# A change to a kernel

A Trainium2 kernel in raw Bass. Each change is traced through the code before it is run; then its result is given, and at the end why.

## The inputs

From the reference program:

~~~python
kernel_name = 'mk_seq_postln_d1_jaxref_r4_f91004'
_drawn_inputs = setup_inputs
def setup_inputs(seed: int=0):
    np.random.seed(seed)
    _w = jnp.asarray
    def _L0_attn_setup():
        import jax, jax.numpy as jnp
        import numpy as np
        B_SZ, L, D, N, R = (2, 512, 512, 128, 128)
        key = jax.random.key(seed)
        ks = jax.random.split(key, 8)
        s = lambda k, shape: jax.random.normal(k, shape, jnp.float32) * 0.02
        return {'x': jax.random.normal(ks[0], (B_SZ, L, D), jnp.float32), 'norm_w': jnp.ones((D,), jnp.float32), 'select_proj_w': s(ks[1], (D, D)), 'select_proj_b': jnp.zeros((D,), jnp.float32), 'select_gate': jnp.ones((D,), jnp.float32), 'x_proj_w': s(ks[2], (R + 2 * N, D)), 'dt_proj_w': s(ks[3], (D, R)), 'dt_proj_b': jnp.zeros((D,), jnp.float32), 'A_log': s(ks[4], (D, N)), 'D_param': jnp.ones((D,), jnp.float32), 'out_proj_w': s(ks[5], (D, D))}
    _L0_attn_in = _L0_attn_setup()
    def _L0_ffn_setup():
        import jax, jax.numpy as jnp
        import numpy as np
        DIM_IN = 512
        DIM_HIDDEN = 2048
        key = jax.random.key(seed)
        k_x, k_g, k_u, k_d = jax.random.split(key, 4)
        s_in = 1.0 / np.sqrt(DIM_IN)
        s_hid = 1.0 / np.sqrt(DIM_HIDDEN)
        x = jax.random.normal(k_x, (4, 512, DIM_IN), dtype=jnp.float32)
        w_gate = jax.random.uniform(k_g, (DIM_HIDDEN, DIM_IN), jnp.float32, -s_in, s_in)
        w_up = jax.random.uniform(k_u, (DIM_HIDDEN, DIM_IN), jnp.float32, -s_in, s_in)
        w_down = jax.random.uniform(k_d, (DIM_IN, DIM_HIDDEN), jnp.float32, -s_hid, s_hid)
        return {'x': x, 'w_gate': w_gate, 'w_up': w_up, 'w_down': w_down}
    _L0_ffn_in = _L0_ffn_setup()
    _d = {'L0_attn_x': _L0_attn_in['x'], 'L0_attn_norm_w': _L0_attn_in['norm_w'], 'L0_attn_select_proj_w': _L0_attn_in['select_proj_w'], 'L0_attn_select_proj_b': _L0_attn_in['select_proj_b'], 'L0_attn_select_gate': _L0_attn_in['select_gate'], 'L0_attn_x_proj_w': _L0_attn_in['x_proj_w'], 'L0_attn_dt_proj_w': _L0_attn_in['dt_proj_w'], 'L0_attn_dt_proj_b': _L0_attn_in['dt_proj_b'], 'L0_attn_A_log': _L0_attn_in['A_log'], 'L0_attn_D_param': _L0_attn_in['D_param'], 'L0_attn_out_proj_w': _L0_attn_in['out_proj_w'], 'L0_ffn_w_gate': _L0_ffn_in['w_gate'], 'L0_ffn_w_up': _L0_ffn_in['w_up'], 'L0_ffn_w_down': _L0_ffn_in['w_down']}
    _x0 = _d['L0_attn_x']
    _d['L0_attn_x'] = jax.random.normal(jax.random.fold_in(jax.random.key(seed), 1), (2, 1024, 512), dtype=_x0.dtype)
    del _x0
    return _d
def setup_inputs(seed=0):
    import zlib
    import numpy as np
    out = dict(_drawn_inputs(seed))
    spreads = {'L0_attn_norm_w': (1.0, 0.2),
     'L0_attn_select_proj_b': (0.0, 0.8),
     'L0_attn_select_gate': (1.0, 0.6),
     'L0_attn_dt_proj_b': (0.0, 0.8),
     'L0_attn_D_param': (1.0, 0.2)}
    factors = {'L0_attn_dt_proj_w': 8.0, 'L0_attn_A_log': 38.692}
    for name, (base, spread) in spreads.items():
        noise = np.random.default_rng([zlib.crc32(name.encode()), seed]).standard_normal(out[name].shape)
        drawn = base * np.exp(spread * noise) if base else spread * noise
        out[name] = jnp.asarray(drawn.astype(out[name].dtype))
    for name, factor in factors.items():
        out[name] = (out[name] * factor).astype(out[name].dtype)
    return out
~~~

## The kernel

This version passes the check below. Parts that the changes do not touch are left out, as marked.

~~~python
from contextlib import ExitStack
import concourse.bass as bass
from concourse import mybir
BATCH, SEQ, D, N, R, HID = 2, 1024, 512, 128, 128, 2048
P = 128
KB = D // P
TB = 128
CHUNKS = SEQ // TB
TC = BATCH * TB
TOK = BATCH * SEQ
HB = HID // P
XP = R + 2 * N
NV = 4
G = 4
GP = P // G
BS = 4
PAIR = 2
COLS = BATCH * BS * GP
BLOCKS = SEQ // BS
TILES_P = KB // PAIR * BLOCKS
PER_CHUNK = TB // BS
A_RING = 4
CS = 8
# ... lines 24 to 32 stand in the diff
SLOTS = 2
HB_RING = 4
TILES_14 = 3
TILES_IN_A = 16
def exp_slot(q):
    return max(4 * q - 8 * (A_RING - 1), 2 * (q - 2))
EXP_AT = {exp_slot(q): q for q in range(2, TILES_P)}
P_AT = {exp_slot(q) - (2 if exp_slot(q) > 2 * (q - 2) else 0): q for q in range(2, TILES_P)}
DEXP_AHEAD = 8
EMPTIED_BY = {"ms": "root", "sel": "gate", "xp": "xpc", "dtp": "pre", "ut": "utc", "yt": "ymc", "outp": "ln1",
              "vt": "vtc", "gu": "act", "down": "dnc", "back": "ln2"}
PARTS = {"sel": 2, "outp": 2, "gu": 2, "down": 4}
AHEAD = ("ms", "sel", "xp", "dtp", "ut")
# ... lines 46 to 52 stand in the diff
        yield from [("sel", 2 * j, 3), ("sel", 2 * j + 1, 4), ("gate", j, 1)]
    yield "mask", 0, 1
    yield "mask", 1, 3
    for j in range(2):
        yield "xs", j, 0
# ... lines 58 to 64 stand in the diff
UNITS = CHUNKS + 1
def halves(x):
    return (0, 1) if x < LAST else (x - LAST,)
def stages_behind(x):
    both, ws, wide = x < LAST, halves(x), int(x < LAST - 1)
    ahead = W_RING if both else (TILES_14 if x == LAST else HB)
    if x <= LAST:
        for j in range(ahead):
            yield "tile", j, 0
    for w in ws:
        yield from [("xd", w, 0), ("ya", w, 0)] if w == ws[0] else [("xd*", w, 0), ("ya*", w, 0)]
    for w in ws:
        yield from [("yt", w, 2 + wide), ("ymc", w, 2)]
# ... lines 78 to 84 stand in the diff
    for hb in range(HB):
        yield from [("gu", 2 * hb, first), ("gu", 2 * hb + 1, second), ("act", hb, 1)]
        if hb + ahead < TILES:
            yield "tile", hb + ahead, 0
        if hb % 2:
            yield from [("gm*", hb // 2, 0), ("gp*", hb // 2, 0)]
    yield "rest", 0, 2 * wide
    for m in range(KB):
        for q in range(4):
            yield "down", 4 * m + q, (2 + q % 2 * wide if both else 1)
            if q % 2 and HB + ahead + 2 * m + q // 2 < TILES:
# ... lines 96 to 102 stand in the diff
    if c < LAST:
        threads.append([0, c + 1, list(stages_before())])
    if c == LAST:
        threads.append([2 * SLOTS * GP + 4, LAST, list(stages_behind(LAST))])
    if c > 0:
        x = c - 1 if c < CHUNKS else LAST + 1
        threads.append([0, x, list(stages_behind(x))])
    emptied, taken = 0, {}
    while threads:
        thread = min(threads, key=lambda t: t[0])
        slot, x, stages = thread
        stage, j, gap = stages[0]
        stage, star = stage.rstrip("*"), stage.endswith("*")
        first = stage in EMPTIED_BY and j % PARTS.get(stage, 1) == 0
        if first and slot < emptied:
            thread[0] = emptied
            continue
        if first:
            place = slot
            for s, _, g in stages:
                if s == EMPTIED_BY[stage]:
                    break
                place += g
            emptied = place + 1
        if stage in PIECES:
            group = -(-slot // GROUP)
            columns = 2 * P if stage in ("gm", "gp") and x >= LAST else 4 * P
            while taken.get(group, 0) + columns > 4 * P:
                group += 1
            taken[group] = taken.get(group, 0) + columns
            plan.setdefault(GROUP * group, []).append((stage, x, j))
            thread[0] = thread[0] if star else GROUP * (group + 1)
        else:
# ... lines 136 to 142 left out
def build(nc, xT, x_rows, vecs, d_row, sel_wT, xproj_wT, dt_wT, out_wT, A_log, gu_w, down_w, out_rows):
# ... lines 144 to 146 left out
    ctx = ExitStack()
    with ctx:
        def sb(name, shape):
            return ctx.enter_context(nc.sbuf_tensor(name, shape, f32))
        def ps(name, shape):
            return ctx.enter_context(nc.psum_tensor(name, shape, f32))
# ... lines 153 to 159 stand in the diff
        half = sb("half", [P, 1])
        eps_rms = sb("eps_rms", [P, 1])
        eps_ln = sb("eps_ln", [P, 1])
        vec = sb("vec", [P, NV, KB])
        half_gate = sb("half_gate", [P, KB])
        half_gate_bias = sb("half_gate_bias", [P, KB])
# ... lines 166 to 172 left out
        BCt = [sb(f"BCt{i}", [P, 2, TC]) for i in range(2)]
        dexp = sb("dexp", [P, E_RING, PAIR * BATCH, BS, GP])
        a = sb("a", [P, A_RING, BATCH, BS, D])
        u_bc = sb("u_bc", [P, U_RING, BATCH * D])
# ... lines 177 to 179 left out
        pre = sb("pre", [P, 2, TC])
        t_both = sb("t_both", [P, 2, 2, TC])
        t_exp, t_one = t_both[:, 0, :, :], t_both[:, 1, :, :]
        ut_sb = [t.rearrange("p k t -> p (k t)") for t in (t_exp, t_one)]
        rstd = sb("rstd", [P, TC])
        xp_out = rstd
# ... lines 186 to 192 stand in the diff
        sg = sb("sg", [P, HB_RING, TC])
        up = sb("up", [P, HB_RING, TC])
        w_ring = sb("w_ring", [P, W_RING, WT])
        flat_U = U[:, :, :].rearrange("p k t -> p (k t)")
        flat_sel = w_sel[:, :, :].rearrange("p k m -> p (k m)")
        flat_xp = w_xp[:, :, :].rearrange("p k m -> p (k m)")
# ... lines 199 to 202 left out
        def v(x, w):
            return flat_U[:, D:] if x == LAST else v_all[:, w, :]
        def ymodT(x, w):
            return w_dt[:, :] if x == LAST else ymodT_all[:, w, :]
        def squares(x):
            if x == LAST:
                return pre[:, :, :].rearrange("p k t -> p (k t)")
            return gated_all[:, KB:KB + 2, :, :].rearrange("p b w t -> p (b w t)")
# ... lines 211 to 226 left out
        def tile_of(x, j):
            if x == LAST:
                return tiles_14[j % TILES_14]
            if x > LAST:
                flat = a[:, :, :, :, :].rearrange("p i b t d -> p (i b t d)")
                return flat[:, j % TILES_IN_A * WT:(j % TILES_IN_A + 1) * WT]
            return w_ring[:, (TILES * x + j) % W_RING, :]
        def loaded(x, j):
            if x == LAST:
                return d_w14[j % TILES_14], 16 * (j // TILES_14 + 1)
            if x > LAST:
                return d_w15[j % TILES_IN_A], 16 * (j // TILES_IN_A + 1)
            return d_w[(TILES * x + j) % W_RING], 16 * ((TILES * x + j) // W_RING + 1)
# ... lines 240 to 243 left out
        m_ps = banks[:, G:G + BATCH, :]
# ... lines 245 to 247 left out
        d_vec, d_skips, d_wsel, d_wxp, d_wdt, d_alog, d_wout = (
            sem(s) for s in ("d_vec", "d_skips", "d_wsel", "d_wxp", "d_wdt", "d_alog", "d_wout"))
        d_x, d_us = sem("d_x"), sem("d_us")
        d_out = [sem(f"d_out{i}") for i in range(2)]
        d_xt = [sem(f"d_xt{i}") for i in range(2)]
        d_u = [sem(f"d_u{i}") for i in range(U_RING)]
        d_w = [sem(f"d_w{i}") for i in range(W_RING)]
        d_w14 = [sem(f"d_w14_{i}") for i in range(TILES_14)]
        d_w15 = [sem(f"d_w15_{i}") for i in range(TILES_IN_A)]
# ... lines 257 to 270 stand in the diff
        turns, norms = {}, {}
        for c in range(-1, CHUNKS + 1):
            if c == CHUNKS:
                first_tail = len(turns)
            for slot in sorted(plans[c]):
                for stage, x, j in plans[c][slot]:
# ... lines 277 to 283 left out
        def bank(stage, x, j):
            turn = turns[stage, x, j]
            if turn < first_scan:
                return banks_before[turn % len(banks_before)]
            if turn >= first_tail:
                return banks_behind[(turn - first_tail) % len(banks_behind)]
            return work
        def free(stage, x, j):
            turn = turns[stage, x, j]
            if turn < first_scan:
                return turn - len(banks_before) + 1
            if turn >= first_tail:
                return max(first_tail, turn - len(banks_behind) + 1)
            return turn
        def emptied(stage, x, j):
            return turns[stage, x, j] + 1
        def sync(e):
            e.dma_start(A[:, :, :], A_log.rearrange("(k p) n -> p k n", p=P)).then_inc(d_alog, 16)
            e.dma_start(vec[:, :, :], vecs).then_inc(d_vec, 16)
            e.dma_start(w_sel[:, :, :], sel_wT.rearrange("(k p) m -> p k m", p=P)).then_inc(d_wsel, 16)
            e.dma_start(w_xp[:, :, :], xproj_wT.rearrange("(k p) m -> p k m", p=P)).then_inc(d_wxp, 16)
            e.dma_start(w_dt[:, :], dt_wT).then_inc(d_wdt, 16)
            e.dma_start(w_out[:, :, :], out_wT.rearrange("(k p) m -> p k m", p=P)).then_inc(d_wout, 16)
            e.dma_start(d_skip[:, :], d_row.partition_broadcast(P)).then_inc(d_skips, 16)
            def x_window(x, w):
                if x == LAST:
                    e.wait_ge(s_ut, BATCH * CHUNKS)
# ... lines 311 to 316 stand in the diff
                    e.wait_ge(d_us, 16 * BATCH * (c + 1))
                if t >= U_RING:
                    e.wait_ge(s_h, BATCH * (t - U_RING + 1))
                e.dma_start(u_bc[:, slot, :], u_scratch[t, :, :].rearrange("b d -> (b d)").partition_broadcast(P)
                            ).then_inc(d_u[slot], 16)
                if t % TB == TB - 16:
                    for w in halves(c if c < LAST else LAST + 1):
# ... lines 324 to 329 stand in the diff
            T, both = dt[x % 2], slice(2 * j, 2 * j + 2)
            n = 2 * x + j
            if stage == "xn":
                e.wait_ge(s_rms, x + 1)
                e.wait_ge(s_xw, KB * x + 2 * (j + 1))
                e.tensor_tensor(U[:, both, :], U[:, both, :], rstd[:, :].unsqueeze(1).to_broadcast([P, 2, TC]), ALU.mult
                                ).then_inc(s_xn, 1)
            elif stage == "xs":
                e.wait_ge(s_mask, n + 1)
                e.wait_ge(s_sel, 2 * (x + 1))
                e.tensor_tensor(U[:, both, :], U[:, both, :], T[:, both, :], ALU.mult).then_inc(s_xs, 1)
            elif stage == "c1":
                e.wait_ge(s_soft, 5 * (n + 1))
                e.tensor_tensor(t_exp, t_exp, t_one, ALU.subtract).then_inc(s_c1, 1)
            elif stage == "c2":
                e.wait_ge(s_c1, n + 1)
                e.tensor_tensor(T[:, both, :], T[:, both, :], t_exp, ALU.add).then_inc(s_c2, 1)
# ... lines 347 to 377 left out
        def gpsimd(e):
# ... lines 379 to 391 left out
            def diagonals(q):
                blk, half_d = q // 2, q % 2
# ... lines 394 to 400 left out
                e.tensor_tensor(dexp[:, q % E_RING, :, :, :],
                                spread[:, :].unsqueeze(1).unsqueeze(1).to_broadcast(shape),
                                by_step[:, :, first:first + BS].unsqueeze(3).to_broadcast(shape), ALU.mult
                                ).then_inc(s_dexp, 1)
            for q in range(DEXP_AHEAD):
                diagonals(q)
            for t in range(SEQ):
                c = t // TB
                if t % 2 == 0:
                    if t // 2 + DEXP_AHEAD < TILES_P:
                        e.wait_ge(s_m, BATCH * (t + 1))
                        diagonals(t // 2 + DEXP_AHEAD)
                else:
                    for slot in range(SLOTS * (t % TB - 1), SLOTS * (t % TB + 1)):
                        for stage, x, j in plans[c].get(slot, ()):
                            if stage in PIECES:
                                e.wait_ge(s_m, BATCH * (t + 1))
# ... lines 418 to 424 stand in the diff
            e.memset(eps_rms[:, :], 1e-6).then_inc(s_const, 1)
            e.memset(eps_ln[:, :], 1e-5).then_inc(s_const, 1)
            e.wait_ge(d_vec, 16)
            e.tensor_scalar(half_gate[:, :], sel_g, 0.5, None, ALU.mult).then_inc(s_gates, 1)
            e.wait_ge(s_gates, 1)
            e.tensor_tensor(half_gate_bias[:, :], half_gate[:, :], sel_b, ALU.mult).then_inc(s_gates, 1)
# ... lines 431 to 433 left out
            e.wait_ge(s_work, first_scan)
            e.wait_ge(s_zero, 2)
            for t in range(SEQ):
                c, blk, s, tl = t // TB, t // BS, t % BS, t % TB
                if s == 0:
                    e.wait_ge(s_exp, 2 * (blk + 1))
                for b in range(BATCH):
                    if t:
                        e.wait_ge(s_h, BATCH * (t - 1) + b + 1)
                    e.tensor_tensor(m_ps[:, b, :], a[:, blk % A_RING, b, s, :],
                                    h[:, (t - 1) % H_RING, b * D:(b + 1) * D], ALU.mult).then_inc(s_m, 1)
                e.wait_ge(d_u[t % U_RING], 16 * (t // U_RING + 1))
                if t >= H_RING:
# ... lines 447 to 458 stand in the diff
        def scalar(e):
            def log_table():
                e.preload_act_table_set("natural_log_exp_and_others")
            def before(x, stage, j):
                T = dt[x % 2]
                both = slice(2 * j, 2 * j + 2)
                if stage == "x_in":
                    if x:
# ... lines 467 to 478 stand in the diff
                    for k in range(KB):
                        e.activation(U[:, k, :], U[:, k, :], ACT.Copy, scale=norm_w[:, k:k + 1]).then_inc(s_xw, 1)
                elif stage == "root":
                    log_table()
                    e.wait_ge(s_ms, x + 1)
                    if x == 0:
                        e.wait_ge(s_const, 6)
                    else:
                        e.wait_ge(s_dtp, 2 * x)
                    e.activation(rstd[:, :], bank("ms", x, 0)[:, 0:TC], ACT.Ln, bias=eps_rms[:, :]).then_inc(s_work, 1)
                    e.wait_ge(s_work, emptied("ms", x, 0))
                    e.activation(rstd[:, :], rstd[:, :], ACT.Exp, scale=-0.5).then_inc(s_rms, 1)
                elif stage == "gate":
# ... lines 492 to 494 left out
                    for k in (2 * j, 2 * j + 1):
                        last = e.activation(T[:, k, :], bank("sel", x, j)[:, k % 2 * TC:(k % 2 + 1) * TC], ACT.Tanh,
                                            bias=half_gate_bias[:, k:k + 1], scale=half_gate[:, k:k + 1])
# ... lines 498 to 502 left out
                elif stage == "xpc":
                    e.wait_ge(s_xp, 3 * x + j + 1)
                    if j < 2:
                        if x >= 2:
                            e.wait_ge(*((s_cz, TB // CS * (x - 1)) if j else (s_h, BATCH * TB * (x - 1))))
                        dst = BCt[x % 2][:, j, :]
                    else:
                        e.wait_ge(s_xn, 2 * (x + 1))
                        dst = xp_out[:, :]
                    e.activation(dst, bank("xp", x, j)[:, 0:TC], ACT.Copy).then_inc(s_work, 1)
                elif stage == "pre":
                    e.wait_ge(s_dtp, 2 * x + j + 1)
                    if 2 * x + j:
                        e.wait_ge(s_dt, 2 * x + j)
                    for i in range(2):
                        last = e.activation(pre[:, i, :], bank("dtp", x, j)[:, i * TC:(i + 1) * TC], ACT.Identity,
# ... lines 519 to 542 stand in the diff
                        e.wait_ge(s_u, 2 * (x + 1))
# ... lines 544 to 595 stand in the diff
                    elif x and j == halves(x)[0]:
                        e.wait_ge(s_down, 4 * KB * min(x, LAST))
                    e.activation(ymodT(x, j), bank("yt", x, j), ACT.Copy).then_inc(s_work, 1)
                elif stage == "ln1":
# ... lines 600 to 606 stand in the diff
                        e.wait_ge(s_xp, 3 * CHUNKS)
                    elif x and j == halves(x)[0]:
                        e.wait_ge(s_back, 2 * min(x, LAST))
                    e.activation(vT_of(x, j), bank("vt", x, j).rearrange("p (k t) -> p k t", k=KB), ACT.Copy
                                 ).then_inc(s_work, 1)
                elif stage == "act":
                    n, cols = HB * x + j, columns_of(x)
                    src = bank("gu", x, j)
                    gate, ring = sg[:, n % HB_RING, 0:cols], n % HB_RING
                    e.wait_ge(s_gu, n + 1)
                    if n >= HB_RING:
                        e.wait_ge(s_gated, (n - HB_RING) // 2 + 1)
                    if x == LAST and j == 0:
                        e.wait_ge(s_sel, 2 * CHUNKS)
                    e.activation(gate, src[:, 0:cols], ACT.Tanh, scale=0.5).then_inc(s_th, 1)
                    e.activation(hidden(x, j), src[:, 0:cols], ACT.Copy)
                    e.activation(up[:, ring, 0:cols], src[:, TC:TC + cols], ACT.Copy).then_inc(s_work, 1)
                    e.wait_ge(s_th, n + 1)
                    e.activation(gate, gate, ACT.Identity, bias=half[:, :], scale=0.5).then_inc(s_sg, 1)
                elif stage == "dnc":
                    e.wait_ge(s_down, 4 * (KB * x + j + 1))
# ... lines 628 to 635 stand in the diff
                if first == 0:
                    e.wait_ge(s_work, emptied("xp", c, 0))
                if blk >= CZ_RING:
                    e.wait_ge(s_y, CS * (blk - CZ_RING + 1))
                width = GP * BATCH * CS
                start = GP - 1 + width * (blk % CZ_RING)
                e.activation(cz[:, start:start + width].rearrange("p (b t z) -> p b t z", b=BATCH, z=GP)[:, :, :, 0],
                             BCt[c % 2][:, 1, :].rearrange("p (b t) -> p b t", b=BATCH)[:, :, first:first + CS], ACT.Copy
                             ).then_inc(s_cz, 1)
            def exponents(q, src):
                blk = q // 2
                e.wait_ge(s_p, q + 1)
                if blk >= A_RING:
                    e.wait_ge(s_m, BATCH * BS * (blk - A_RING + 1))
# ... lines 650 to 655 stand in the diff
                    e.wait_ge(s_ya, w - 1)
                for half_d in range(2):
                    part = slice(half_d * PAIR * P, (half_d + 1) * PAIR * P)
                    last = e.activation(y_sb[:, w % 2, part].rearrange("p (i g j) -> p g i j", i=PAIR, g=G),
                                        y_ps[:, part].rearrange("p (g i j) -> p g i j", i=PAIR, g=G), ACT.Copy)
                last.then_inc(s_ycp, 1)
            log_table()
            for slot in sorted(plans[-1]):
                for stage, x, j in plans[-1][slot]:
                    before(x, stage, j)
                    if stage == "x_in":
                        e.wait_ge(d_alog, 16)
# ... lines 668 to 689 stand in the diff
            window(WINDOWS - 1)
            for slot in sorted(plans[CHUNKS]):
                for stage, x, j in plans[CHUNKS][slot]:
                    behind(x, stage, j)
        def tensor(e):
            def product(dst, pairs):
                for i, (w, x) in enumerate(pairs):
                    last = e.matmul(dst, w, x, start=i == 0, stop=i == len(pairs) - 1)
                return last
            def take(stage, x, j):
                count = free(stage, x, j)
                if count > 0:
                    e.wait_ge(s_work, count)
                return bank(stage, x, j)
            def before(x, stage, j):
                T = dt[x % 2]
                if stage == "ms":
                    dst = take(stage, x, j)
# ... lines 708 to 714 stand in the diff
                        e.wait_ge(d_wsel, 16)
                    e.wait_ge(s_xn, 2 * (x + 1))
                    last = product(dst[:, j % 2 * TC:(j % 2 + 1) * TC],
                                   [(w_sel[:, k, j * P:(j + 1) * P], U[:, k, :]) for k in range(KB)])
                    if j % 2:
                        last.then_inc(s_sel, 1)
                elif stage == "xp":
                    dst = take(stage, x, j)
                    if x == 0 and j == 0:
                        e.wait_ge(d_wxp, 16)
                    e.wait_ge(s_xs, 2 * (x + 1))
                    m = (1, 2, 0)[j]
                    product(dst[:, 0:TC], [(w_xp[:, k, m * P:(m + 1) * P], U[:, k, :]) for k in range(KB)]
                            ).then_inc(s_xp, 1)
                elif stage == "dtp":
                    dst = take(stage, x, j)
# ... lines 731 to 738 left out
                elif stage == "ut":
                    dst = take(stage, x, j)
# ... lines 741 to 748 left out
            def behind(x, stage, j):
                cols = columns_of(x)
                if stage == "yt":
                    dst = take(stage, x, j)
                    e.wait_ge(s_ya, window_of(x, j) + 1)
# ... lines 754 to 756 left out
                    last.then_inc(s_yt, 1)
                elif stage == "outp":
                    w, second = j // 2, j % 2
                    dst = (bank if second else take)(stage, x, w)
                    if x == 0 and j == 0:
                        e.wait_ge(d_wout, 16)
                    e.wait_ge(s_work, emptied("yt", x, w))
                    if second:
                        e.wait_ge(d_xt[w], 16 * (min(x, LAST) + 1))
                        for k in (2, 3):
                            e.matmul(dst, ymodT(x, w)[:, k * P:(k + 1) * P], w_out[:, k, :], start=False, stop=False)
                        e.matmul(dst, ident[:, :], x_tok(x, w), start=False, stop=True).then_inc(s_outp, 1)
                    else:
                        for k in (0, 1):
# ... lines 771 to 777 stand in the diff
                    last.then_inc(s_vt, 1)
                elif stage == "gu":
                    hb, g = j // 2, j % 2
                    gu = tile_of(x, hb).rearrange("p (g k m) -> p g k m", g=2, k=KB)
                    dst = (bank if g else take)(stage, x, hb)
                    if j == 0:
                        e.wait_ge(s_work, emptied("vt", x, halves(x)[-1]))
                    if g == 0:
                        e.wait_ge(*loaded(x, hb))
                    last = product(dst[:, g * TC:g * TC + cols], [(gu[:, g, k, :], vT(x)[:, k, :]) for k in range(KB)])
                    if g:
                        last.then_inc(s_gu, 1)
                elif stage == "down":
                    m, part, sub = j // 4, j % 4 // 2, j % 2
                    tile = tile_of(x, HB + 2 * m + part).rearrange("p (b m) -> p b m", b=HB // 2)
                    dst = (bank if j % 4 else take)(stage, x, m)[:, 0:cols]
                    if sub == 0:
                        e.wait_ge(*loaded(x, HB + 2 * m + part))
                    for i in range(HB // 4):
                        hb = part * (HB // 2) + sub * (HB // 4) + i
# ... lines 798 to 802 left out
                elif stage == "back":
                    dst = take(stage, x, j)
# ... lines 805 to 811 left out
            def exponents(q, dst):
# ... lines 813 to 815 left out
                for i in range(PAIR):
                    for g in range(G):
                        rows = slice(g * GP, (g + 1) * GP)
# ... lines 819 to 865 left out
def kernel(L0_attn_x, L0_attn_norm_w, L0_attn_select_proj_w, L0_attn_select_proj_b, L0_attn_select_gate,
# ... lines 867 to 871 left out
    def T(w):
# ... lines 873 to 899 left out
    rows = r.results[0]["out_rows"].reshape(WINDOWS, 2, BATCH, GP, D).transpose(2, 0, 3, 1, 4)
    return np.ascontiguousarray(rows).reshape(BATCH, SEQ, D)
~~~

## The check

Each version is built for the chip and then run in the instruction-level simulator with its race detector on. The run must end, and the outputs must be finite and agree with the reference within bounds. A version can fail by a data race, a semaphore race, a deadlock, NaN or inf, wrong values, a read of memory that it has not written, or a refusal by the build. The simulator fills memory that was never written with NaN and refuses most reads of bytes that still belong to an earlier tile.

## Change 1, to the kernel above

~~~diff
--- before.py
+++ after.py
@@ -24,9 +24,10 @@
 WIN = 2 * GP
 WINDOWS = SEQ // WIN
 H_RING = 6
-U_RING = 5
-E_RING = 4
-CZ_RING = 3
+U_RING = 6
+Z_AHEAD = 2
+E_RING = 3
+CZ_RING = 2
 W_RING = 2
 WT = 2 * KB * P
 TILES = HB + 2 * KB
@@ -46,7 +47,7 @@
 PIECES = ("xn", "xs", "c1", "c2", "c3", "c4", "xd", "ya", "gm", "gp")
 GROUP = 2 * SLOTS
 def stages_before():
-    yield from [("x_in", 0, 6), ("sq", 0, 4), ("ms", 0, 4), ("root", 0, 4)]
+    yield from [("x_in", 0, 6), ("sq", 0, 2), ("sq", 1, 2), ("ms", 0, 4), ("root", 0, 4)]
     for j in range(2):
         yield "xn", j, 0
     for j in range(2):
@@ -58,7 +59,7 @@
     for m in range(3):
         yield from [("xp", m, 4), ("xpc", m, 1)]
     for j in range(2):
-        yield from [("dtp", j, 3), ("pre", j, 1), ("soft", j, 7), ("c1", j, 0), ("c2", j, 0), ("c3", j, 0), ("c4", j, 0)]
+        yield from [("dtp", j, 3), ("pre", j, 2), ("soft", 3 * j, 2), ("soft", 3 * j + 1, 3), ("soft", 3 * j + 2, 2), ("c1", j, 0), ("c2", j, 0), ("c3", j, 0), ("c4", j, 0)]
     for b in range(BATCH):
         yield from [("ut", b, 3), ("utc", b, 1)]
 LAST = CHUNKS - 1
@@ -78,7 +79,7 @@
         if x == UNITS - 1:
             for j in range(TILES_IN_A - TILES_IN_A // A_RING, HB):
                 yield "tile", j, 0
-        yield from [("outp", 2 * w, 3), ("outp", 2 * w + 1, 3 + wide), ("ln1", w, 2 * w if both else 4)]
+        yield from [("outp", 2 * w, 3), ("outp", 2 * w + 1, 3 + wide), ("ln1", w, 2), ("ln1b", w, 2 * w if both else 2)]
     for w in ws:
         yield from [("vt", w, 3), ("vtc", w, 2)]
     first, second = (2, 2 + wide) if both else (0, 2)
@@ -96,7 +97,7 @@
                 yield "tile", HB + ahead + 2 * m + q // 2, 0
         yield "dnc", m, 1
     for w in ws:
-        yield from [("back", w, 3 + wide), ("ln2", w, 1 + wide)]
+        yield from [("back", w, 3 + wide), ("ln2", w, 1 + wide), ("ln2b", w, 0)]
 def timetable(c):
     plan = {}
     threads = []
@@ -153,7 +154,7 @@
         def sem(name):
             return ctx.enter_context(nc.semaphore(name))
         ident = sb("ident", [P, P])
-        mean_mat = sb("mean_mat", [P, P])
+        mean_col = sb("mean_col", [P, 1])
         spread = sb("spread", [P, GP])
         one = sb("one", [P, 1])
         minus_one = sb("minus_one", [P, 1])
@@ -186,7 +187,7 @@
         y_sb = sb("y_sb", [P, 2, D])
         x_tok_all = sb("x_tok", [P, 2, D])
         v_all = sb("v", [P, 2, D])
-        stat = sb("stat", [P, 8])
+        stat = sb("stat", [P, 2, 5])
         vT_all = sb("vT", [P, KB, 2, P])
         gated_all = sb("gated", [P, HB, 2, P])
         ymodT_all = gated_all[:, 0:KB, :, :].rearrange("p (w b) x t -> p w (b x t)", w=2)
@@ -257,14 +258,14 @@
         s_const, s_ident, s_zero, s_spread, s_gates, s_A = (
             sem(s) for s in ("s_const", "s_ident", "s_zero", "s_spread", "s_gates", "s_A"))
         s_work = sem("s_work")
-        s_dexp, s_p, s_exp, s_cz, s_m, s_h, s_y, s_ycp = (
-            sem(s) for s in ("s_dexp", "s_p", "s_exp", "s_cz", "s_m", "s_h", "s_y", "s_ycp"))
+        s_dexp, s_p, s_exp, s_cz, s_z, s_m, s_h, s_y, s_ycp = (
+            sem(s) for s in ("s_dexp", "s_p", "s_exp", "s_cz", "s_z", "s_m", "s_h", "s_y", "s_ycp"))
         s_sq, s_xw, s_ms, s_rms, s_xn, s_sel, s_mask, s_xs, s_xp, s_dtp = (
             sem(s) for s in ("s_sq", "s_xw", "s_ms", "s_rms", "s_xn", "s_sel", "s_mask", "s_xs", "s_xp", "s_dtp"))
         s_soft, s_relu, s_c1, s_c2, s_dt, s_u, s_ut = (
             sem(s) for s in ("s_soft", "s_relu", "s_c1", "s_c2", "s_dt", "s_u", "s_ut"))
-        s_xd, s_ya, s_yt, s_outp, s_ln, s_vt, s_gu, s_th, s_sg, s_gm, s_gated, s_down, s_back = (
-            sem(s) for s in ("s_xd", "s_ya", "s_yt", "s_outp", "s_ln", "s_vt", "s_gu", "s_th", "s_sg", "s_gm",
+        s_xd, s_ya, s_yt, s_outp, s_ln_a, s_ln_b, s_vt, s_gu, s_th, s_sg, s_gm, s_gated, s_down, s_back = (
+            sem(s) for s in ("s_xd", "s_ya", "s_yt", "s_outp", "s_ln_a", "s_ln_b", "s_vt", "s_gu", "s_th", "s_sg", "s_gm",
                              "s_gated", "s_down", "s_back"))
         norm_w, sel_b, sel_g, dt_b = (vec[:, i, :] for i in range(NV))
         plans = {c: timetable(c) for c in range(-1, CHUNKS + 1)}
@@ -311,6 +312,34 @@
                 elif x:
                     e.wait_ge(s_outp, 2 * min(x, LAST) - 1 + w)
                 e.dma_start(x_tok(x, w), x_rows[window_of(x, w)]).then_inc(d_xt[w], 16)
+            def place_free(x, j, ahead):
+                gone = j - ahead
+                if gone < HB:
+                    e.wait_ge(s_gu, HB * x + gone + 1)
+                else:
+                    e.wait_ge(s_down, 4 * KB * x + 2 * (gone - HB) + 2)
+            def tile(x, j):
+                if x < LAST:
+                    if j >= W_RING:
+                        place_free(x, j, W_RING)
+                    elif x:
+                        place_free(x - 1, TILES + j, W_RING)
+                elif x == LAST:
+                    if j == 0:
+                        e.wait_ge(s_xp, 3 * CHUNKS)
+                    elif j == 1:
+                        e.wait_ge(s_dexp, 2 * PER_CHUNK * LAST)
+                        e.wait_ge(s_u, 2 * LAST)
+                    elif j == 2:
+                        e.wait_ge(d_us, 16 * BATCH * CHUNKS)
+                    else:
+                        place_free(x, j, TILES_14)
+                elif j < TILES_IN_A:
+                    e.wait_ge(s_m, BATCH * BS * (BLOCKS - A_RING + j // (TILES_IN_A // A_RING) + 1))
+                else:
+                    place_free(x, j, TILES_IN_A)
+                src = gu_w[j] if j < HB else down_w[(j - HB) // 2, (j - HB) % 2]
+                e.dma_start(tile_of(x, j), src).then_inc(loaded(x, j)[0], 16)
             for t in range(SEQ):
                 c, slot = t // TB, t % U_RING
                 if t % TB == 0:
@@ -324,6 +353,18 @@
                         x_window(c if c < LAST else LAST + 1, w)
                 if t == LAST * TB + 16:
                     x_window(LAST, 0)
+                for place in (SLOTS * (t % TB), SLOTS * (t % TB) + 1):
+                    for stage, x, j in plans[c].get(place, ()):
+                        if stage == "tile":
+                            tile(x, j)
+                if t % BS == 1 and t > SEQ - BS * A_RING + BS:
+                    gone = t // BS - (BLOCKS - A_RING) - 1
+                    for j in range(TILES_IN_A // A_RING):
+                        tile(LAST + 1, gone * (TILES_IN_A // A_RING) + j)
+            for place in sorted(plans[CHUNKS]):
+                for stage, x, j in plans[CHUNKS][place]:
+                    if stage == "tile":
+                        tile(x, j)
             for w in range(2):
                 e.wait_ge(d_out[w], 16 * CHUNKS)
         def piece_before(e, x, stage, j):
@@ -418,7 +459,7 @@
                             piece_before(e, x, stage, j)
                             piece_behind(e, x, stage, j)
         def vector(e):
-            e.memset(mean_mat[:, :], 1.0 / D).then_inc(s_const, 1)
+            e.memset(mean_col[:, :], 1.0 / D).then_inc(s_const, 1)
             e.memset(one[:, :], 1.0).then_inc(s_const, 1)
             e.memset(minus_one[:, :], -1.0).then_inc(s_const, 1)
             e.memset(half[:, :], 0.5).then_inc(s_const, 1)
@@ -447,12 +488,12 @@
                     e.wait_ge(s_y, t - H_RING + 1)
                 if tl == 0:
                     e.wait_ge(s_work, emptied("xp", c, 0))
-                for b in range(BATCH):
-                    e.wait_ge(s_m, BATCH * t + b + 1)
-                    part = slice(b * D, (b + 1) * D)
-                    e.scalar_tensor_tensor(h[:, t % H_RING, part], u_bc[:, t % U_RING, part],
-                                           BCt[c % 2][:, 0, b * TB + tl:b * TB + tl + 1], m_ps[:, b, :], ALU.mult, ALU.add
-                                           ).then_inc(s_h, 1)
+                e.wait_ge(s_m, BATCH * t + 1)
+                e.scalar_tensor_tensor(h[:, t % H_RING, 0:D], u_bc[:, t % U_RING, 0:D], BCt[c % 2][:, 0, tl:tl + 1],
+                                       m_ps[:, 0, :], ALU.mult, ALU.add).then_inc(s_h, 1)
+                e.wait_ge(s_m, BATCH * t + 2)
+                e.wait_ge(s_z, t + 1)
+                e.tensor_tensor(h[:, t % H_RING, D:], m_ps[:, 1, :], u_bc[:, t % U_RING, D:], ALU.add).then_inc(s_h, 1)
             for slot in sorted(plans[CHUNKS]):
                 for stage, x, j in plans[CHUNKS][slot]:
                     piece_behind(e, x, stage, j)
@@ -467,12 +508,13 @@
                         e.wait_ge(s_ut, BATCH * x)
                     e.dma_start(U[:, :, :], xT[:, x * TC:(x + 1) * TC].rearrange("(k p) t -> p k t", p=P)
                                 ).then_inc(d_x, 16)
-                elif stage == "sq":
+                elif stage == "sq" and j == 0:
                     e.wait_ge(d_x, 16 * (x + 1))
                     if x >= 2:
                         e.wait_ge(s_dexp, 2 * PER_CHUNK * (x - 1))
                         e.wait_ge(s_u, 2 * (x - 1))
                     e.activation(T[:, :, :], U[:, :, :], ACT.Square).then_inc(s_sq, 1)
+                elif stage == "sq":
                     e.wait_ge(s_sq, x + 1)
                     if x == 0:
                         e.wait_ge(d_vec, 16)
@@ -519,24 +561,30 @@
                                             bias=dt_b[:, 2 * j + i:2 * j + i + 1])
                     last.then_inc(s_work, 1)
                 elif stage == "soft":
-                    n = 5 * (2 * x + j)
-                    log_table()
-                    e.wait_ge(s_work, emptied("dtp", x, j))
-                    if 2 * x + j:
-                        e.wait_ge(s_c2, 2 * x + j)
-                    if x and j == 0:
-                        e.wait_ge(d_us, 16 * BATCH * x)
-                    e.activation(t_exp, pre[:, :, :], ACT.Abs).then_inc(s_soft, 1)
-                    e.wait_ge(s_soft, n + 1)
-                    e.activation(pre[:, :, :], pre[:, :, :], ACT.Relu).then_inc(s_relu, 1)
-                    e.activation(t_exp, t_exp, ACT.Exp, scale=-1.0).then_inc(s_soft, 1)
-                    e.wait_ge(s_soft, n + 2)
-                    if j == 0:
-                        e.wait_ge(s_xs, 2 * (x + 1))
-                    e.activation(T[:, both, :], t_exp, ACT.Ln, bias=one[:, :]).then_inc(s_soft, 1)
-                    e.activation(t_one, t_exp, ACT.Identity, bias=one[:, :]).then_inc(s_soft, 1)
-                    e.wait_ge(s_soft, n + 4)
-                    e.activation(t_one, t_one, ACT.Identity, bias=minus_one[:, :]).then_inc(s_soft, 1)
+                    half_d, part = j // 3, j % 3
+                    both = slice(2 * half_d, 2 * half_d + 2)
+                    n = 5 * (2 * x + half_d)
+                    if part == 0:
+                        e.wait_ge(s_work, emptied("dtp", x, half_d))
+                        if 2 * x + half_d:
+                            e.wait_ge(s_c2, 2 * x + half_d)
+                        if x and half_d == 0:
+                            e.wait_ge(d_us, 16 * BATCH * x)
+                        e.activation(t_exp, pre[:, :, :], ACT.Abs).then_inc(s_soft, 1)
+                        e.wait_ge(s_soft, n + 1)
+                        e.activation(pre[:, :, :], pre[:, :, :], ACT.Relu).then_inc(s_relu, 1)
+                    elif part == 1:
+                        log_table()
+                        e.activation(t_exp, t_exp, ACT.Exp, scale=-1.0).then_inc(s_soft, 1)
+                        e.wait_ge(s_soft, n + 2)
+                        if half_d == 0:
+                            e.wait_ge(s_xs, 2 * (x + 1))
+                        e.activation(T[:, both, :], t_exp, ACT.Ln, bias=one[:, :]).then_inc(s_soft, 1)
+                    else:
+                        e.wait_ge(s_soft, n + 3)
+                        e.activation(t_one, t_exp, ACT.Identity, bias=one[:, :]).then_inc(s_soft, 1)
+                        e.wait_ge(s_soft, n + 4)
+                        e.activation(t_one, t_one, ACT.Identity, bias=minus_one[:, :]).then_inc(s_soft, 1)
                 elif stage == "utc":
                     e.wait_ge(s_ut, BATCH * x + j + 1)
                     if j == 0:
@@ -544,52 +592,26 @@
                     e.activation(ut_sb[j], bank("ut", x, j), ACT.Copy).then_inc(s_work, 1)
                     e.wait_ge(s_work, emptied("ut", x, j))
                     e.dma_start(u_scratch[x * TB:(x + 1) * TB, j, :], ut_sb[j]).then_inc(d_us, 16)
-            def layer_norm(src, turn, x, w, n):
-                rows = v(x, w)
-                e.activation(rows, src, ACT.Identity, accum_out=stat[:, 0:1]).then_inc(s_work, 1)
+            def center(src, turn, x, w, n):
+                rows, st = v(x, w), stat[:, n % 2, :]
+                e.activation(rows, src, ACT.Identity, accum_out=st[:, 0:1]).then_inc(s_work, 1)
                 e.wait_ge(s_work, turn)
-                e.activation(stat[:, 1:2], stat[:, 0:1], ACT.Copy, scale=-1.0 / D).then_inc(s_ln, 1)
-                e.wait_ge(s_ln, 6 * n + 1)
-                e.activation(rows, rows, ACT.Identity, bias=stat[:, 1:2]).then_inc(s_ln, 1)
-                e.wait_ge(s_ln, 6 * n + 2)
-                e.activation(squares(x), rows, ACT.Square, accum_out=stat[:, 2:3]).then_inc(s_ln, 1)
+                e.activation(st[:, 1:2], st[:, 0:1], ACT.Copy, scale=-1.0 / D).then_inc(s_ln_a, 1)
+                e.wait_ge(s_ln_a, 3 * n + 1)
+                e.activation(rows, rows, ACT.Identity, bias=st[:, 1:2]).then_inc(s_ln_a, 1)
+                e.wait_ge(s_ln_a, 3 * n + 2)
+                e.activation(squares(x), rows, ACT.Square, accum_out=st[:, 2:3]).then_inc(s_ln_a, 1)
+            def normalize(x, w, n):
+                rows, st = v(x, w), stat[:, n % 2, :]
                 log_table()
-                e.wait_ge(s_ln, 6 * n + 3)
-                e.activation(stat[:, 3:4], stat[:, 2:3], ACT.Ln, scale=1.0 / D, bias=eps_ln[:, :]).then_inc(s_ln, 1)
-                e.wait_ge(s_ln, 6 * n + 4)
-                e.activation(stat[:, 4:5], stat[:, 3:4], ACT.Exp, scale=-0.5).then_inc(s_ln, 1)
-                e.wait_ge(s_ln, 6 * n + 5)
-                e.activation(rows, rows, ACT.Copy, scale=stat[:, 4:5]).then_inc(s_ln, 1)
-            def place_free(x, j, ahead):
-                gone = j - ahead
-                if gone < HB:
-                    e.wait_ge(s_gu, HB * x + gone + 1)
-                else:
-                    e.wait_ge(s_down, 4 * KB * x + 2 * (gone - HB) + 2)
+                e.wait_ge(s_ln_a, 3 * n + 3)
+                e.activation(st[:, 3:4], st[:, 2:3], ACT.Ln, scale=1.0 / D, bias=eps_ln[:, :]).then_inc(s_ln_b, 1)
+                e.wait_ge(s_ln_b, 3 * n + 1)
+                e.activation(st[:, 4:5], st[:, 3:4], ACT.Exp, scale=-0.5).then_inc(s_ln_b, 1)
+                e.wait_ge(s_ln_b, 3 * n + 2)
+                e.activation(rows, rows, ACT.Copy, scale=st[:, 4:5]).then_inc(s_ln_b, 1)
             def behind(x, stage, j):
-                if stage == "tile":
-                    if x < LAST:
-                        if j >= W_RING:
-                            place_free(x, j, W_RING)
-                        elif x:
-                            place_free(x - 1, TILES + j, W_RING)
-                    elif x == LAST:
-                        if j == 0:
-                            e.wait_ge(s_xp, 3 * CHUNKS)
-                        elif j == 1:
-                            e.wait_ge(s_dexp, 2 * PER_CHUNK * LAST)
-                            e.wait_ge(s_u, 2 * LAST)
-                        elif j == 2:
-                            e.wait_ge(d_us, 16 * BATCH * CHUNKS)
-                        else:
-                            place_free(x, j, TILES_14)
-                    elif j < TILES_IN_A:
-                        e.wait_ge(s_m, BATCH * BS * (BLOCKS - A_RING + j // (TILES_IN_A // A_RING) + 1))
-                    else:
-                        place_free(x, j, TILES_IN_A)
-                    src = gu_w[j] if j < HB else down_w[(j - HB) // 2, (j - HB) % 2]
-                    e.dma_start(tile_of(x, j), src).then_inc(loaded(x, j)[0], 16)
-                elif stage == "ymc":
+                if stage == "ymc":
                     e.wait_ge(s_yt, window_of(x, j) + 1)
                     if x == LAST:
                         e.wait_ge(s_dtp, 2 * CHUNKS)
@@ -600,7 +622,9 @@
                     e.wait_ge(s_outp, window_of(x, j) + 1)
                     if x == LAST:
                         e.wait_ge(s_dt, 2 * CHUNKS)
-                    layer_norm(bank("outp", x, j), emptied("outp", x, j), x, j, norms[stage, x, j])
+                    center(bank("outp", x, j), emptied("outp", x, j), x, j, norms["ln1", x, j])
+                elif stage == "ln1b":
+                    normalize(x, j, norms["ln1", x, j])
                 elif stage == "vtc":
                     e.wait_ge(s_vt, window_of(x, j) + 1)
                     if x == LAST:
@@ -628,8 +652,10 @@
                     e.activation(vT(x)[:, j, :], bank("down", x, j)[:, 0:columns_of(x)], ACT.Copy).then_inc(s_work, 1)
                 elif stage == "ln2":
                     e.wait_ge(s_back, window_of(x, j) + 1)
-                    layer_norm(bank("back", x, j), emptied("back", x, j), x, j, norms[stage, x, j])
-                    e.wait_ge(s_ln, 6 * (norms[stage, x, j] + 1))
+                    center(bank("back", x, j), emptied("back", x, j), x, j, norms["ln2", x, j])
+                elif stage == "ln2b":
+                    normalize(x, j, norms["ln2", x, j])
+                    e.wait_ge(s_ln_b, 3 * (norms["ln2", x, j] + 1))
                     e.dma_start(out_rows[window_of(x, j)], v(x, j)).then_inc(d_out[j], 16)
             def columns(blk):
                 c, first = CS * blk // TB, CS * blk % TB
@@ -650,6 +676,13 @@
                 dst = a[:, blk % A_RING, :, :, q % 2 * PAIR * P:(q % 2 + 1) * PAIR * P]
                 e.activation(dst.rearrange("p b t (x j) -> p x (b t) j", j=GP),
                              src.rearrange("p g (i r j) -> p (g i) r j", i=PAIR, j=GP), ACT.Exp, scale=-1.0).then_inc(s_exp, 1)
+            def scaled(t):
+                c, tl = t // TB, t % TB
+                if tl == 0:
+                    e.wait_ge(s_work, emptied("xp", c, 0))
+                e.wait_ge(d_u[t % U_RING], 16 * (t // U_RING + 1))
+                row = u_bc[:, t % U_RING, D:]
+                e.activation(row, row, ACT.Copy, scale=BCt[c % 2][:, 0, TB + tl:TB + tl + 1]).then_inc(s_z, 1)
             def window(w):
                 e.wait_ge(s_y, WIN * (w + 1))
                 if w >= 2:
@@ -668,22 +701,21 @@
                         e.activation(A[:, :, :], A[:, :, :], ACT.Exp).then_inc(s_A, 1)
             e.wait_ge(s_zero, 1)
             columns(0)
-            columns(1)
             for q in range(2):
                 exponents(q, (p_ps, banks[:, G:, :])[q])
+            for t in range(Z_AHEAD):
+                scaled(t)
             for t in range(SEQ):
                 c = t // TB
                 if t >= WIN and t % WIN == 2:
                     window(t // WIN - 1)
-                if t % CS == 5 and t // CS + 2 < SEQ // CS:
-                    columns(t // CS + 2)
-                if t % BS == 1 and t > SEQ - BS * A_RING + BS:
-                    gone = t // BS - (BLOCKS - A_RING) - 1
-                    for j in range(TILES_IN_A // A_RING):
-                        behind(LAST + 1, "tile", gone * (TILES_IN_A // A_RING) + j)
+                if t % CS == 4 and t // CS + 1 < SEQ // CS:
+                    columns(t // CS + 1)
                 for i in range(SLOTS):
                     if SLOTS * t + i in EXP_AT:
                         exponents(EXP_AT[SLOTS * t + i], p_ps)
+                    if i == 0 and t + Z_AHEAD < SEQ:
+                        scaled(t + Z_AHEAD)
                     for stage, x, j in plans[c].get(SLOTS * (t % TB) + i, ()):
                         behind(x, stage, j)
                         before(x, stage, j)
@@ -708,7 +740,7 @@
                     if x == 0:
                         e.wait_ge(s_const, 6)
                     e.wait_ge(s_sq, x + 1)
-                    product(dst[:, 0:TC], [(mean_mat[:, :], T[:, k, :]) for k in range(KB)]).then_inc(s_ms, 1)
+                    product(dst[:, 0:TC], [(mean_col[:, :].to_broadcast([P, P]), T[:, k, :]) for k in range(KB)]).then_inc(s_ms, 1)
                 elif stage == "sel":
                     dst = (bank if j % 2 else take)(stage, x, j // 2)
                     if x == 0 and j == 0:
@@ -771,7 +803,7 @@
                             e.matmul(dst, ymodT(x, w)[:, k * P:(k + 1) * P], w_out[:, k, :], start=k == 0, stop=False)
                 elif stage == "vt":
                     dst = take(stage, x, j)
-                    e.wait_ge(s_ln, 6 * (norms["ln1", x, j] + 1))
+                    e.wait_ge(s_ln_b, 3 * (norms["ln1", x, j] + 1))
                     for k in range(KB):
                         last = e.matmul(dst[:, k * P:(k + 1) * P], v(x, j)[:, k * P:(k + 1) * P], ident[:, :], start=True,
                                         stop=True)
~~~

### Trace

1. The hunks, in order.
- Constants: `U_RING` 5→6, `E_RING` 4→3, `CZ_RING` 3→2, and new `Z_AHEAD`=2.
- Timetable: `sq` in two parts, `pre` gap 2, `soft` in three parts, and new `ln1b` and `ln2b`.
- Buffers: `mean_mat` becomes `mean_col` [P,1], and `stat` becomes [P,2,5].
- Semaphores: `s_z` is added, and `s_ln` splits into `s_ln_a` and `s_ln_b`.
- Sync: takes over `place_free`/`tile` and issues weight tiles inside its u-row loop.
- Vector: batch 1 of h becomes a `tensor_tensor` that waits on `s_z`.
- Scalar: split stages, `center`/`normalize`, `scaled(t)` in place on `u_bc[..., D:]`, and `columns` one block ahead.
- PE: a stride-0 `mean_col` operand, and `vt` waits on `s_ln_b`.

2. Space. `u_bc` gains 2·512·4 = 4096 B. `dexp` loses 4·4·32·4 = 2048 B. One cz slot is 32·2·8·4 = 2048 B, and the printed `start` follows `CZ_RING`. `mean_mat` loses 508 B and `stat` gains 8 B. The net is not a growth.

3. `E_RING`=3. Does GPSIMD stall in its opening `diagonals(0..7)`? The wait inside is left out. If slot reuse needs `s_p >= q-2`, q=7 needs product 4, at slot 4 (t=2). No piece of plan 0 is that early, since the first `xn` follows 18 slots of gaps. Later, `diagonals(t/2+8)` would need product t/2+5. That is at slot 2t-6 for q>10, already past. No stall shows.

4. `CZ_RING`=2. `columns(b)` runs at t=8(b-1)+4 and waits `s_y >= 8(b-1)`, which is y through step 8(b-1)-1. At b=2 that is t=12 against s_y≥8. The last is b=127, t=1012 against s_y≥1008. Readers first need block b at t=8b. The order holds.

5. `scaled(t)`. It waits `d_u[t%6] >= 16*(t//6+1)`, multiplies the batch 1 row by B and increments `s_z`. Vector waits `s_z >= t+1`. The refill waits `s_h >= 2*(t-5)`, so both h parts of step t-6 are finished, and its scaling with them. The overwrite of `BCt[x%2][:,0]` waits `s_h >= 256*(x-1)`, behind all scalings of chunk x-2. The `tensor_tensor` has one PSUM input, which VectorE allows. No race here.

6. LayerNorm. `s_ln_a` and `s_ln_b` each rise by 3 per norm. `normalize` waits `3n+3`, `3n+1`, `3n+2`. `vt` waits `s_ln_b >= 3(n+1)`, the final write of `rows`. `ln2b` waits the same before its DMA. `n%2` separates the stats. The counts agree.

7. `soft`. Per half, the five increments are Abs, Exp, Ln, add one, subtract one. Part 2 waits n+3 and then n+4, and `c1` waits 5(n+1). `c2` of the previous half guards `t_exp`. The read of `pre` by Abs follows `emptied("dtp")`. These hold.

8. Tiles on the sync queue. Sync runs in order: iteration t issues row u(t), then the tiles of places 2t and 2t+1. A blocked tile therefore holds back u(t+1). Scalar at step τ, i=0, runs `scaled(τ+2)` before its `behind` stages of that slot. Question: can a tile at iteration t wait for a scalar stage at step t-1 or later?

9. The full-width `gu` case. The slots are gu s, gu s+2, act s+5, tile s+6 (wide). The tile waits for the second gu. That gu's bank comes from an emptying stage at s-1 or before, 7 slots before the tile. Scalar has then needed at most `scaled(t-1)`. No cycle.

10. The narrow `gu` case, x=LAST=7. The slots are gu s, gu s, act s+2, tile s+3. The previous emptying stage is at s-1, four slots earlier, so at step t-2. It needs u(t), which is already issued. This closes too.

11. The narrow `down` case. The gap is `1` when `both` is false. The slots are down0 d, down1 d+1, tile d+2, down2 d+2, down3 d+3, `dnc` d+4, next down0 d+5. A tile follows q=1 while `16+3+2m < 24`, hence tiles 19, 21 and 23 at m=0,1,2. Tile 21 calls `place_free(7, 21, 3)`: gone=18, waiting `s_down >= 112+4+2 = 118`, which is down q=1 of m=1.

12. The chain behind that count. Down0 of m=1 calls `take`. In the scan the bank is `work` and `free` returns `turn`, so PE waits for the preceding turn's emptying. That is `dnc` m=0 at slot d-1. For m=0 it is the last `act`, also at d-1, unless the other thread intervenes.

13. Take d odd, so that d+2 = 2t+1. The tile is in sync iteration t. The emptying stage is at d-1 = 2t-2, scalar step t-1, i=0. There `scaled(t+1)` comes first and waits `d_u` for row t+1. Sync issues that row only in iteration t+1, after the tile. The tile waits for down1, down1 comes after down0 on PE, down0 waits for `dnc`, and `dnc` comes after `scaled(t+1)`. The cycle is closed. The sixth ring slot does not help, because the row is never issued.

14. Does such a d occur? Consecutive down groups of this unit start at d, d+5 and d+10, so the parity alternates and one of m=0,1,2 is odd if the thread runs alone. Unit 7 starts at slot 132 in plan 7. It needs about 3+7+4+48+20+4 = 86 bank slots. Unit 6, with `wide`=0, needs about 6+14+8+80+36+8 = 152 and starts at 0. Roughly 120 of those are spent before 132, and the smaller-slot rule shares the rest. Unit 7's downs then fall around 225–250, after unit 6 has drained. The steps are about 112–125 of the last chunk, where `t+2 < SEQ` still holds. Lines 136–142 are left out, so exact slots are not computed.

15. `mean_col[:, :].to_broadcast([P,P])` steps within the partition from dim 0, with every column 1/512. This gives the same product as before. The Trainium skill's PSUM page bounds only the output of a matmul here, and that is unchanged.

16. Weighing. The arithmetic, counts and rings hold. The cycle of step 13 rests on queue order alone, so once a narrow down group starts on an odd slot behind an even-slot emptying stage, every schedule meets it. It comes late in the last chunk, with no earlier fault found. The forecast is a deadlock among sync, scalar and PE. The remaining doubt is the exact parity in the plan.

Verdict before the run: it deadlocks (chance of passing: 17 in 100).

### Result

The version deadlocked.

~~~text
DeadlockException: Deadlock detected!
simulate(): machine quiescent with 17 timeline(s) still parked — deadlock:
  core 0 I-20243: parked on SemWait { wait: SyncWait { sync_type: semaphore, id: 118, ant_name: Some("d_u5"), wait_mode: sem_ge_imm, wait_value: Some(2704), wait_reg: None }, receive_overhead_ns: 11 }
  core 0 I-2495: parked on SemWait { wait: SyncWait { sync_type: semaphore, id: 185, ant_name: Some("s_down"), wait_mode: sem_ge_imm, wait_value: Some(118), wait_reg: None }, receive_overhead_ns: 0 }
  core 0 I-34846: parked on SemWait { wait: SyncWait { sync_type: semaphore, id: 146, ant_name: Some("s_work"), wait_mode: sem_ge_imm, wait_value: Some(295), wait_reg: None }, receive_overhead_ns: 12 }
  core 0 I-35268: parked on SemWait { wait: SyncWait { sync_type: semaphore, id: 96, ant_name: Some("barrier_Pool_Activation_PE_DVE_SP_gather"), wait_mode: sem_ge_imm, wait_value: Some(4), wait_reg: None }, receive_overhead_ns: 8 }
  core 0 I-8567: parked on SemWait { wait: SyncWait { sync_type: semaphore, id: 118, ant_name: Some("d_u5"), wait_mode: sem_ge_imm, wait_value: Some(2704), wait_reg: None }, receive_overhead_ns: 8 }
[cut]
~~~

## Trying a fix

Step 13 found it: `s_down` 118 is tile 21's wait in sync iteration 1012, and both `d_u5` 2704 waits (16·169) need row 1013, queued behind it. `s_work` 295 is likely `take`'s; the list is cut. Repair: issue each step's tiles only after row step+`Z_AHEAD`.

~~~diff
--- before.py
+++ after.py
@@ -354,6 +354,6 @@
                 if t == LAST * TB + 16:
                     x_window(LAST, 0)
-                for place in (SLOTS * (t % TB), SLOTS * (t % TB) + 1):
-                    for stage, x, j in plans[c].get(place, ()):
+                for place in range(SLOTS * max(t - Z_AHEAD, 0), SLOTS * (t - Z_AHEAD + 1 if t < SEQ - 1 else SEQ)):
+                    for stage, x, j in plans[place // (SLOTS * TB)].get(place % (SLOTS * TB), ()):
                         if stage == "tile":
                             tile(x, j)
~~~

A tile of step p now follows row p+2, the last row that scalar needs through step p, so stages before the tile can finish. Row p+2 needs only h of step p-4, which no later tile feeds. The final iteration issues the last three steps' tiles, so none is lost. No buffer or count changes. The remaining risk is a fault in the tail, beyond step 1013, that the deadlock hid. Chance of passing: 82 in 100.

The patched version deadlocked.

~~~text
DeadlockException: Deadlock detected!
simulate(): machine quiescent with 17 timeline(s) still parked — deadlock:
  core 0 I-20359: parked on SemWait { wait: SyncWait { sync_type: semaphore, id: 151, ant_name: Some("s_z"), wait_mode: sem_ge_imm, wait_value: Some(1024), wait_reg: None }, receive_overhead_ns: 7 }
  core 0 I-20361: parked on DeviceAcquire { device: Engine { engine: DVE, component: WAIT_STAGE }, role: OTHER, parts: DeviceParts { mask: 65535, mode: 0 } }
  core 0 I-2555: parked on SemWait { wait: SyncWait { sync_type: semaphore, id: 180, ant_name: Some("s_gu"), wait_mode: sem_ge_imm, wait_value: Some(129), wait_reg: None }, receive_overhead_ns: 0 }
  core 0 I-34950: parked on SemWait { wait: SyncWait { sync_type: semaphore, id: 146, ant_name: Some("s_work"), wait_mode: sem_ge_imm, wait_value: Some(299), wait_reg: None }, receive_overhead_ns: 12 }
[cut]
~~~

### A second try, on top of the first

The first fault is gone; another shows. Sync's `s_gu` 129 is tail tile (8,16), and vector's `s_z` 1024 needs `scaled(1023)`. Scalar's line is cut. Recounting `timetable(7)`, with lines 136-142 likely plain slot advance, unit 7 wins every tie from slot 178: its back falls at 246, `ln2` at 249, and unit 6's second back at 250. The new gaps made that order. `ln2` of (7,0) likely waits `s_back` 15 from `window_of`, but only 14 backs precede. The fifteenth, (6,1), likely waits in `take` for `s_work` 299, which that `ln2` must give. The old count would also be too low for (6,1). A repair can count backs in issue order; `turns` holds it, and no slot moves.

~~~diff
--- before.py
+++ after.py
@@ -652,5 +652,5 @@
                     e.activation(vT(x)[:, j, :], bank("down", x, j)[:, 0:columns_of(x)], ACT.Copy).then_inc(s_work, 1)
                 elif stage == "ln2":
-                    e.wait_ge(s_back, window_of(x, j) + 1)
+                    e.wait_ge(s_back, sum(k[0] == "back" and n <= turns["back", x, j] for k, n in turns.items()))
                     center(bank("back", x, j), emptied("back", x, j), x, j, norms["ln2", x, j])
                 elif stage == "ln2b":
~~~

Each `ln2` now waits for exactly the backs issued up to its own: 14 for (7,0), 15 for (6,1), 16 for (8,1). Elsewhere the number is unchanged. `norms` already follows plan order, and `d_out` counts per window. In plan 7 the other stages of units 6 and 7 keep window order by the recount. The left-out `turns` lines and a hidden tail fault remain as risks. Chance of passing: 80 in 100.

The patched version passed the check.

The run confirms that both waits now close in the simulator; it was not run on a chip. The patch cures both faults and places the tile loads up to two steps later in sync's queue. The slots, `window_of`, the building of `turns` and the raise of `s_back` rest on left-out lines, and scalar's line in the second message is cut, so the second fault is inferred, though the last run bears it out. "Row p+2 needs only h of step p-4" is false at chunk starts, which also wait on `d_us`. `vtc`'s `s_back` count still assumes window order; `ln2` of (6,1), ahead of it on scalar, covers unit 8.

## Why change 1 failed

The first fault is one of queue order: a queue that feeds a per-step ring may not wait for an event which itself needs a later row of that ring. The Trainium skill's DMA page has a DMA's wait served on the issuing sequencer before dispatch. Before change 1 the tile loads stood on scalar and there was no `scaled`, so no row waited behind a tile and scalar read no row.

The second fault is one of counting. A wait on one counter shared by all windows has to use the order in which PE issues the increments, not the window's number. `window_of` gives that order only while the timetable keeps the windows in turn. By a recount that rests on left-out lines, the earlier gaps likely kept unit 6's second back ahead of unit 7's.

By the same queue order a chip should hang too, but this version was not run on one.

The trace in hindsight. The forecast was right, and steps 11 to 13 decided it.

Step 15 is false in "steps within the partition from dim 0": dim 0 gives the partitions, and the broadcast is the later dim with step 0. Step 16 is false in "The arithmetic, counts and rings hold": the count in `ln2`'s wait on `s_back` did not.

Step 14 was an estimate resting on left-out lines; the result fits a tile at slot 233, inside its range. Its "after unit 6 has drained" likely fails: the recount leaves unit 6's second back for slot 250, and that is where the second fault lay. The trace checked the LayerNorm counts but not `s_back`.

The patched version keeps the tiles on sync and needed both mends.

To carry over. When waiting loads move onto a queue that also feeds a per-step ring, trace each wait back through PE and the emptying engine, and check that it needs no row the same queue issues later, taking both slot parities. When gaps in a timetable change, check that each shared counter is still raised in the order that its waits assume.
